# A change to a kernel

A Trainium2 kernel in raw Bass. Each change is traced through the code before it is run; then its result is given, and at the end why.

## The inputs

The reference program's inputs, by name, type and shape:

~~~text
dense_ctx: float32 [1024, 16]
ids: int32 [1024, 32]
tbl_0: float32 [1250, 64]
tbl_1: float32 [12500, 64]
tbl_2: float32 [12500, 64]
tbl_3: float32 [125000, 64]
tbl_4: float32 [125000, 64]
tbl_5: float32 [12500, 64]
tbl_6: float32 [125000, 64]
tbl_7: float32 [1250, 64]
tbl_8: float32 [1000, 64]
tbl_9: float32 [12500, 64]
tbl_10: float32 [1000, 64]
tbl_11: float32 [12500, 64]
tbl_12: float32 [1250, 64]
tbl_13: float32 [1000, 64]
tbl_14: float32 [12500, 64]
tbl_15: float32 [1250, 64]
tbl_16: float32 [1000, 64]
tbl_17: float32 [12500, 64]
tbl_18: float32 [1000, 64]
tbl_19: float32 [1250, 64]
tbl_20: float32 [1250, 64]
tbl_21: float32 [1000, 64]
tbl_22: float32 [1000, 64]
tbl_23: float32 [12500, 64]
tbl_24: float32 [1000, 64]
tbl_25: float32 [1250, 64]
tbl_26: float32 [1250, 64]
tbl_27: float32 [1250, 64]
tbl_28: float32 [1000, 64]
tbl_29: float32 [1000, 64]
tbl_30: float32 [1000, 64]
tbl_31: float32 [1000, 64]
W_top1: float32 [208, 512]
b_top1: float32 [512]
W_top2: float32 [512, 256]
b_top2: float32 [256]
W_top3: float32 [256, 1]
L0_rec_W1: float32 [128, 1024]
L0_rec_b1: float32 [128]
L0_rec_W2: float32 [128, 2048]
L0_rec_b2: float32 [128]
~~~

## The kernel

This version passes the check below. Lines that stand in the diff are not repeated here, as marked.

~~~python
import concourse.bass as bass
from concourse import mybir
from contextlib import ExitStack
B = 1024
F = 32
D = 64
O = 128
H = 64
DENSE = 16
HID1, HID2 = 512, 256
M1, M2 = HID1 // 128, HID2 // 128
P = 128
CB = 8
N = CB * D
CHUNKS = B // CB
PAIRS = CHUNKS // 2
BT = B // P
GS = P // F
PAIR_GATHERS = 2 * CB // GS
ROW = B * D + 1024
SH = P // F
HALF = F // 2
REM = 2 * HALF
# ... lines 24 to 30 stand in the diff
    i32 = mybir.dt.int32
    ALU = mybir.AluOpType
    ACT = mybir.ActivationFunctionType
    ctx = ExitStack()
    with ctx:
        def sb(name, shape, dt=fp32):
            return ctx.enter_context(nc.sbuf_tensor(name, shape, dt))
        def ps(name, shape):
            return ctx.enter_context(nc.psum_tensor(name, shape, fp32))
        def sem(name):
            return ctx.enter_context(nc.semaphore(name))
        emb = nc.dram_tensor("emb_rows", [2 * F, ROW], fp32, kind="Internal")
        ids_n = sb("ids_n", [PAIRS, GS, PAIR_GATHERS, F], i32)
# ... lines 44 to 71 stand in the diff
        wt1a = sb("wt1a", [P, HID1])
        wt1b = sb("wt1b", [P, HID1])
        wt2 = sb("wt2", [P, HID1 // P, HID2])
        wt3 = sb("wt3", [P, HID2 // P])
        bt1 = sb("bt1", [P, HID1 // P])
        bt2 = sb("bt2", [P, HID2 // P])
# ... lines 78 to 87 stand in the diff
        w2staged = pfar[:, 0, :, :]
        w1staged = pfar[:, 1, 0, :]
        hid1 = [pnear[:, 0, :, :], pnear[:, 1, :, :]]
        hid2 = [prod1[:, 2 * h:2 * h + 2, :] for h in range(2)]
        w1_in = sem("w1_in")
        w2_in = sem("w2_in")
        small_in = sem("small_in")
        top_in = sem("top_in")
        ids_in = sem("ids_in")
        ids_float = sem("ids_float")
        ids_turned = sem("ids_turned")
        idx_all_ready = sem("idx_all_ready")
        idx_ready = sem("idx_ready")
        lookups_begun = sem("lookups_begun")
        rows_gathered = sem("rows_gathered")
        emb_stored = sem("emb_stored")
        top_zero = sem("top_zero")
        ident_zero = sem("ident_zero")
        ident_ready = sem("ident_ready")
        w1_step = sem("w1_step")
        w1_staged = sem("w1_staged")
        w1_second = sem("w1_second")
        w2_wide = sem("w2_wide")
# ... lines 111 to 128 stand in the diff
        z1_ready = sem("z1_ready")
        z2_ready = sem("z2_ready")
        dense_placed = sem("dense_placed")
        top_mm = sem("top_mm")
        top_ready = sem("top_ready")
# ... lines 134 to 139 stand in the diff
        TOP_DMAS = 7
        def diagonals(wide, shift, row0=0):
            base = wide[:, 64 * row0 + shift:64 * row0 + shift + 1]
            return bass.AP(base.tensor, base.offset, [list(base.ap[0]), [SH, K1], [65, F], [1, SH]])
        def in_tiles(staged):
            return staged.rearrange("o (k i q) -> o k i q", k=K1, i=F)
        def columns(staged):
            return [staged[:, k * P:(k + 1) * P] for k in range(K1)]
        def flat(t):
            return t.rearrange("p k o -> p (k o)")
        W1_TURN = (columns(w1staged), P)
        REM_TURN = (w1rem, 3 * REM)
        FAR_TURNS = [(columns(w2staged[:, h, :]), P) for h in range(A2)]
        NEAR_TURNS = [(columns(w2staged[:, A2 + h, :]), P) for h in range(A2)]
# ... lines 154 to 166 stand in the diff
            nc.gpsimd.memset(ident[:, :], 0.0).then_inc(ident_zero, 1)
            pool.wait_ge(ident_zero, 1)
            nc.gpsimd.affine_select(out=ident[:, :], in_=ident[:, :], compare_op=ALU.not_equal, fill=1.0,
                                    base=0, pattern=[[-1, P]], channel_multiplier=1).then_inc(ident_ready, 1)
# ... lines 171 to 190 stand in the diff
                         ).then_inc(ids_in, 16)
            sp.dma_start(table_row[:, :], a["table_rows"]).then_inc(ids_in, 16)
            sp.dma_start(w1n, a["L0_rec_W1"]).then_inc(w1_in, 16)
            sp.dma_start(w2n, a["L0_rec_W2"]).then_inc(w2_in, 16)
# ... lines 195 to 205 stand in the diff
                    sp.dma_start(far[s][:, k, :], src).then_inc(far_in[s], 16)
            def load_rem(col):
# ... lines 208 to 228 stand in the diff
            sp.dma_start(wt1b[:, :], a["W_top1"][O - H:2 * O - H, :]).then_inc(top_in, 16)
            sp.dma_start(wt2[:, :, :], a["W_top2"].rearrange("(k p) n -> p k n", p=P)).then_inc(top_in, 16)
            with nc.allow_non_contiguous_dma(reason="short columns of biases"):
# ... lines 232 to 253 stand in the diff
            sp.wait_ge(y_stored, 16)
        @block.vector
        def _(dve):
            dve.wait_ge(ids_in, 32)
            nc.vector.tensor_copy(ids_f[:, :, :].rearrange("r g (f q) -> r g f q", q=GS),
                                  ids_n[:, :, :, :].rearrange("r q g f -> r g f q")).then_inc(ids_float, 1)
            dve.wait_ge(ids_turned, 1)
            nc.vector.tensor_scalar(idx_all[:, :, :], tp[0][:, 0:PAIR_GATHERS * PAIRS].rearrange(
                "p (g r) -> p g r", g=PAIR_GATHERS), table_row[:, :], None, ALU.add).then_inc(idx_all_ready, 1)
            dve.wait_ge(w1_in, 16)
            w1im = w1n.rearrange("o (i m) -> o i m", i=F)
            w1mi = w1n.rearrange("o (m i) -> o i m", i=F)
            wide1 = w1wide.rearrange("o (i m) -> o i m", m=2 * F)
            nc.vector.tensor_tensor(wide1[:, :, 0:F], w1im, w1mi, ALU.add)
            nc.vector.tensor_tensor(wide1[:, :, F:2 * F], w1im, w1mi, ALU.add)
            for u in range(2):
                last = nc.vector.memset(w1rem[u], 0.0)
            last.then_inc(w1_step, 1)
            dve.wait_ge(w1_step, 1)
            nc.vector.tensor_copy(w1wide[:, 0:65 * (F - 1) + 1:65], w1n[:, 0:(F + 1) * (F - 1) + 1:F + 1]).then_inc(w1_step, 1)
            w16 = w1wide[:, HALF:HALF + 65 * (HALF - 1) + 1:65]
            nc.vector.tensor_copy(w16hi[:, :], w16).then_inc(w1_step, 1)
            dve.wait_ge(w1_step, 3)
            nc.vector.tensor_copy(in_tiles(w1staged), diagonals(w1wide, 0)).then_inc(w1_staged, 1)
            for u in range(2):
                hi0, lo1, hi2 = (w1rem[u][:, b * REM + u:(b + 1) * REM:2] for b in range(3))
                nc.vector.tensor_copy(hi0, w16hi[:, :].bitcast(fp32))
                nc.vector.tensor_tensor(lo1, w16, w16hi[:, :].bitcast(fp32), ALU.subtract)
                last = nc.vector.tensor_copy(hi2, w16hi[:, :].bitcast(fp32))
            last.then_inc(w1_second, 1)
            dve.wait_ge(w2_in, 16)
            wide2 = w2wide.rearrange("o (h m) -> o h m", m=2 * F)
            nc.vector.tensor_copy(wide2[:, :, 0:F], w2n.rearrange("o (h m) -> o h m", m=F)).then_inc(w2_wide, 1)
            dve.wait_ge(w2_wide, 1)
            dve.wait_ge(w2_second, 1)
            for h in range(A2):
                last = nc.vector.tensor_copy(in_tiles(w2staged[:, h, :]), diagonals(w2wide, SH * K1, F * h))
            last.then_inc(far_staged, 1)
            dve.wait_ge(tp_filled, 1)
# ... lines 293 to 348 stand in the diff
            pe.wait_ge(ident_ready, 1)
            pe.wait_ge(ids_float, 1)
            for g in range(PAIR_GATHERS):
                mm = nc.tensor.transpose(tp[0][:, g * PAIRS:(g + 1) * PAIRS], ids_f[:, g, :],
                                         ident[0:PAIRS, 0:PAIRS])
            mm.then_inc(ids_turned, 1)
            pe.wait_ge(idx_all_ready, 1)
            def turn(n, sources, rows):
                if n >= 2:
                    pe.wait_ge(tp_copied, n - 1)
                for k, src in enumerate(sources):
                    mm = nc.tensor.transpose(tp[n % 2][0:rows, k * P:(k + 1) * P], src, ident[:, :])
                mm.then_inc(tp_filled, 1)
            pe.wait_ge(w1_staged, 1)
            turn(0, *W1_TURN)
            pe.wait_ge(w1_second, 1)
            turn(1, *REM_TURN)
            pe.wait_ge(far_staged, 1)
            for h in range(A2):
                turn(2 + h, *FAR_TURNS[h])
            pe.wait_ge(near_staged, 1)
            for h in range(A2):
                turn(4 + h, *NEAR_TURNS[h])
            pe.wait_ge(small_in, 16 * SMALL_DMAS)
            for h in range(2):
                turn(6 + h, *DENSE_TURNS[h])
            def layer1(s):
                for k in range(K1):
# ... lines 377 to 406 stand in the diff
            pe.wait_ge(z1_ready, CHUNKS)
            for h in range(2):
                cols = slice(h * N, (h + 1) * N)
                pe.wait_ge(z2_ready, (h + 1) * CHUNKS // 2)
                for m in range(M1):
                    n, mc = h * M1 + m, slice(m * P, (m + 1) * P)
                    if n >= len(top_acc):
                        pe.wait_ge(top_ready, n - len(top_acc) + 1)
                    acc = top_acc[n % len(top_acc)]
                    nc.tensor.matmul(acc[:, :], wt1a[:, mc], z1[:, cols], start=True, stop=False)
                    nc.tensor.matmul(acc[:, :], wt1b[:, mc], z2[:, cols], start=False, stop=True).then_inc(top_mm, 1)
            for h in range(2):
                for m in range(M2):
                    n = 2 * M1 + h * M2 + m
                    pe.wait_ge(top_ready, max((h + 1) * M1, n - len(top_acc) + 1))
                    for k in range(M1):
                        mm = nc.tensor.matmul(top_acc[n % len(top_acc)][:, :], wt2[:, k, m * P:(m + 1) * P],
                                              hid1[h][:, k, :], start=(k == 0), stop=(k == M1 - 1))
                    mm.then_inc(top_mm, 1)
            for h in range(2):
                pe.wait_ge(top_ready, 2 * M1 + (h + 1) * M2)
                for k in range(M2):
                    mm = nc.tensor.matmul(acc2[h][0:1, :], wt3[:, k:k + 1], hid2[h][:, k, :],
                                          start=(k == 0), stop=(k == M2 - 1))
                mm.then_inc(y_mm, 1)
        @block.scalar
        def _(act):
            def relu_sums(acc, bias, rows, z, c, ready):
                for b in range(CB):
                    cols = slice(b * D, (b + 1) * D)
                    ins = nc.scalar.activation(acc[rows, cols], acc[rows, cols], ACT.Relu, bias=bias[rows, :],
# ... lines 438 to 444 stand in the diff
                act.wait_ge(acc2_ready, c + 1)
                relu_sums(acc2[s], bias2, slice(0, P), z2, c, z2_ready)
            def remainder_hi(pair):
                act.wait_ge(rem_prod_ready, pair + 1)
                nc.scalar.copy(rem_parts[0:REM, :], rem_prod[:, :])
                nc.scalar.copy(rem_parts[REM:2 * REM, :], rem_prod[:, :]).then_inc(rem_hi_ready, 1)
            act.wait_ge(ident_ready, 1)
            nc.scalar.activation(y[0:1, 0:1], ident[0:1, 0:1], ACT.Relu)
            act.wait_ge(w2_in, 16)
            nc.scalar.copy(w2wide.rearrange("o (h m) -> o h m", m=2 * F)[:, :, F:2 * F],
                           w2n.rearrange("o (h m) -> o h m", m=F)).then_inc(w2_second, 1)
            act.wait_ge(w2_second, 1)
            act.wait_ge(w2_wide, 1)
            for h in range(A2):
                last = nc.scalar.copy(in_tiles(w2staged[:, A2 + h, :]), diagonals(w2wide, 0, F * h))
            last.then_inc(near_staged, 1)
            remainder_hi(0)
            act.wait_ge(small_in, 16 * SMALL_DMAS)
# ... lines 463 to 481 stand in the diff
            for layer, (ms, bias, hid) in enumerate(((M1, bt1, hid1), (M2, bt2, hid2))):
                for h in range(2):
                    for m in range(ms):
                        n = layer * 2 * M1 + h * ms + m
                        act.wait_ge(top_mm, n + 1)
                        nc.scalar.activation(hid[h][:, m, :], top_acc[n % len(top_acc)][:, :], ACT.Relu,
                                             bias=bias[:, m:m + 1]).then_inc(top_ready, 1)
            for h in range(2):
                act.wait_ge(y_mm, h + 1)
                nc.scalar.copy(y[0:1, h * N:(h + 1) * N], acc2[h][0:1, :]).then_inc(y_ready, 1)
def kernel(**inputs):
    import numpy as _np
    import concourse.bacc as _bacc
    from concourse import mybir as _mybir
    from concourse.bass_utils import run_bass_kernel_spmd as _run
    nc = _bacc.Bacc("TRN2", target_bir_lowering=False, num_devices=1)
    tables = [_np.asarray(inputs.pop(f"tbl_{f}")) for f in range(F)]
    first_row = _np.cumsum([0] + [t.shape[0] for t in tables[:-1]])
    inputs["tables"] = _np.concatenate(tables, axis=0)
    inputs["table_rows"] = _np.repeat(first_row.astype(_np.float32), GS)[:, None]
    arrays, aps = {}, {}
    for name, value in inputs.items():
        v = _np.ascontiguousarray(value)
        arrays[f"in_{name}"] = v
        aps[name] = nc.dram_tensor(f"in_{name}", v.shape, _mybir.dt.from_np(v.dtype), kind="ExternalInput").ap()
    aps["out"] = nc.dram_tensor("out_y", (B, 1), _mybir.dt.float32, kind="ExternalOutput").ap()
    build_dlrm(nc, aps)
    r = _run(nc, [arrays], core_ids=[0])
    return r.results[0]["out_y"]
~~~

## The check

Each version is built for the chip and then run in the instruction-level simulator with its race detector on. The run must end, and the outputs must be finite and agree with the reference within bounds. A version can fail by a data race, a semaphore race, a deadlock, NaN or inf, wrong values, a read of memory that it has not written, or a refusal by the build. The simulator fills memory that was never written with NaN and refuses most reads of bytes that still belong to an earlier tile. The race detector takes semaphore waits and drains, with what follows from them, as order. Queue order serves between TensorE's matmuls and transposes, except in the row-tile case below; on another engine it does not order a compute instruction's write after an earlier compute instruction's read, whatever the distance. It also counts as data races, when nothing orders them, two engines on one PSUM bank and 32-partition quadrant, reads included; two matmuls from different row tiles of one tiling mode into one bank and quadrant; and two Pool instructions in which different Q7 cores both read or both write the same 16 partitions, the cores being counted from each operand's start partition. A wait on an engine's compute instruction covers its earlier compute instructions. Most reads of SBUF or PSUM bytes last written under another tensor's name are refused, padding included.

## Change 1, to the kernel above

~~~diff
--- before.py
+++ after.py
@@ -24,7 +24,9 @@
 K1 = HALF // SH
 K2 = F // SH - K1
 A2 = H // F
-T = A2 * K1
+T_NEAR = A2 * K1
+T_SPLIT = T_NEAR + K2
+U = 6
 def build_dlrm(nc, a):
     fp32 = mybir.dt.float32
     fp32r = mybir.dt.float32r
@@ -44,28 +46,31 @@
         ids_f = sb("ids_f", [PAIRS, PAIR_GATHERS, F * GS])
         table_row = sb("table_row", [P, 1])
         idx_all = sb("idx_all", [P, PAIR_GATHERS, PAIRS], i32)
-        idx = sb("idx", [P, PAIR_GATHERS], i32)
-        gathered = sb("gathered", [P, PAIR_GATHERS, D])
+        idx = [sb(f"idx_{s}", [P, PAIR_GATHERS], i32) for s in range(3)]
+        gathered = [sb(f"gathered_{s}", [P, PAIR_GATHERS, D]) for s in range(3)]
         ident = sb("ident", [P, P])
         bias1 = sb("bias1", [P, 1])
         bias2 = sb("bias2", [P, 1])
         w1T = sb("w1T", [P, K1, O])
         w1remT = sb("w1remT", [3 * REM, 2, O], fp32r)
-        w2T = sb("w2T", [P, T, O])
-        w2nearT = sb("w2nearT", [P, T, O])
+        w2T = sb("w2T", [P, K2, O])
+        w2hi = sb("w2hi", [P, T_SPLIT, O], fp32r)
+        w2lo = sb("w2lo", [P, T_SPLIT, O], fp32r)
         w16hi = sb("w16hi", [P, HALF], fp32r)
         h0 = [sb(f"h0_{s}", [P, N]) for s in range(2)]
-        near = [sb(f"near_{s}", [P, K1, N]) for s in range(2)]
+        near = [sb(f"near_{s}", [P, K1, N]) for s in range(3)]
         far = [sb(f"far_{s}", [P, K2, N]) for s in range(2)]
         rem_a = sb("rem_a", [REM, N])
         rem_b = sb("rem_b", [REM, N])
         rem_prod = sb("rem_prod", [REM, N])
         rem_parts = sb("rem_parts", [3 * REM, N], fp32r)
         prod1 = sb("prod1", [P, K1, N])
-        x1 = [sb(f"x1_{s}", [H, N]) for s in range(2)]
-        x1rep = [sb(f"x1rep_{s}", [P, A2, N]) for s in range(2)]
+        x1 = sb("x1", [H, N])
+        x1rep = sb("x1rep", [P, A2, N])
         pnear = sb("pnear", [P, A2, K1, N])
         pfar = sb("pfar", [P, A2, K2, N])
+        phi = sb("phi", [P, T_SPLIT, N], fp32r)
+        plo = sb("plo", [P, T_SPLIT, N], fp32r)
         z1 = sb("z1", [P, B])
         z2 = sb("z2", [P, B])
         dense_n = sb("dense_n", [P, BT, DENSE])
@@ -78,10 +83,11 @@
         y = sb("y", [1, B])
         acc1 = [ps(f"acc1_{s}", [P, N]) for s in range(2)]
         acc2 = [ps(f"acc2_{s}", [P, N]) for s in range(2)]
-        tp = [ps(f"tp_{s}", [P, N]) for s in range(2)]
+        x1p = [ps(f"x1p_{s}", [P, A2 * N]) for s in range(2)]
+        tp = [x1p[1][:, h * N:(h + 1) * N] for h in range(2)]
         top_acc = [acc1[0], acc1[1], tp[0], tp[1]]
-        w1n = near[1][:, 0:2, :].rearrange("o a n -> o (a n)")
-        w1rem = [near[1][:, 2, 3 * REM * u:3 * REM * (u + 1)] for u in range(2)]
+        w1n = near[2][:, 0:2, :].rearrange("o a n -> o (a n)")
+        w1rem = [near[2][:, 2, 3 * REM * u:3 * REM * (u + 1)] for u in range(2)]
         w2n = far[1][:, :, :].rearrange("o a n -> o (a n)")
         w1wide = prod1[:, :, :].rearrange("o a n -> o (a n)")
         w2wide = pnear[:, :, :, :].rearrange("o a k n -> o (a k n)")
@@ -111,18 +117,27 @@
         w2_second = sem("w2_second")
         far_staged = sem("far_staged")
         near_staged = sem("near_staged")
+        part_hi = sem("part_hi")
         tp_filled = sem("tp_filled")
         tp_copied = sem("tp_copied")
-        near_in = [sem(f"near_in_{s}") for s in range(2)]
+        near_in = [sem(f"near_in_{s}") for s in range(3)]
         far_in = [sem(f"far_in_{s}") for s in range(2)]
-        x1rep_in = [sem(f"x1rep_in_{s}") for s in range(2)]
+        x1rep_in = sem("x1rep_in")
+        x1p_ready = sem("x1p_ready")
         rem_in = sem("rem_in")
         rem_prod_ready = sem("rem_prod_ready")
         rem_hi_ready = sem("rem_hi_ready")
+        rem_lo_ready = sem("rem_lo_ready")
         p1_ready = sem("p1_ready")
         pnear_ready = sem("pnear_ready")
         pfar_ready = sem("pfar_ready")
-        pnear_used = sem("pnear_used")
+        hi_near_ready = sem("hi_near_ready")
+        hi_far_ready = sem("hi_far_ready")
+        lo_near_ready = sem("lo_near_ready")
+        lo_far_ready = sem("lo_far_ready")
+        hi_near_used = sem("hi_near_used")
+        far_used = sem("far_used")
+        lo_used = sem("lo_used")
         acc1_ready = sem("acc1_ready")
         acc2_ready = sem("acc2_ready")
         x1_ready = sem("x1_ready")
@@ -134,6 +149,7 @@
         y_mm = sem("y_mm")
         y_ready = sem("y_ready")
         y_stored = sem("y_stored")
+        GATHERS = 16 * PAIR_GATHERS
         STORES = 16 * 2
         LOADS = 16 * (1 + K1)
         SMALL_DMAS = 3
@@ -154,13 +170,18 @@
         DENSE_TURNS = [([dense_n[:, 4 * h + t, :] for t in range(4)], DENSE) for h in range(2)]
         N_TURNS = 2 + len(FAR_TURNS) + len(NEAR_TURNS) + len(DENSE_TURNS)
         def software_pipeline(eng, step):
-            step(0, 0, 0, True, False)
-            step(1, 0, 1, True, False)
-            with eng.Fori(1, PAIRS - 1) as pair:
-                step(2 * pair, pair, 0, False, False)
-                step(2 * pair + 1, pair, 1, False, False)
-            step(CHUNKS - 2, PAIRS - 1, 0, False, True)
-            step(CHUNKS - 1, PAIRS - 1, 1, False, True)
+            for c in range(U):
+                step(c, 0, c, c)
+            turns = CHUNKS // U - 1
+            with eng.Fori(1, turns) as turn:
+                for u in range(U):
+                    step(turn * U + u, turn, u, None)
+            for c in range(turns * U, CHUNKS):
+                step(c, c // U, c % U, c)
+        def within(at, ahead):
+            return at is None or at + ahead < CHUNKS
+        def begun(at):
+            return at is None or at > 0
         block = ctx.enter_context(nc.Block())
         @block.gpsimd
         def _(pool):
@@ -171,20 +192,41 @@
             nc.gpsimd.memset(wt1a[0:H, :], 0.0)
             nc.gpsimd.memset(z1[0:H, :], 0.0).then_inc(top_zero, 1)
             pool.wait_ge(idx_all_ready, 1)
-            with pool.Fori(0, PAIRS) as pair:
-                nc.gpsimd.tensor_copy(idx[:, :].unsqueeze(2), idx_all[:, :, bass.ds(pair, 1)]).then_inc(idx_ready, 1)
+            def place_idx(pair, s):
+                nc.gpsimd.tensor_copy(idx[s][:, :].unsqueeze(2), idx_all[:, :, bass.ds(pair, 1)]).then_inc(idx_ready, 1)
                 pool.wait_ge(idx_ready, pair + 1)
                 pool.sem_inc(lookups_begun, 1)
+            def gather(g, s):
+                nc.gpsimd.indirect_dma_start(
+                    out=gathered[s][:, g, :], out_offset=None, in_=a["tables"],
+                    in_offset=bass.IndirectOffsetOnAxis(ap=idx[s][:, g:g + 1], axis=0)).then_inc(rows_gathered, 16)
+            for pair in range(3):
+                place_idx(pair, pair)
                 for g in range(PAIR_GATHERS):
-                    nc.gpsimd.indirect_dma_start(
-                        out=gathered[:, g, :], out_offset=None, in_=a["tables"],
-                        in_offset=bass.IndirectOffsetOnAxis(ap=idx[:, g:g + 1], axis=0)).then_inc(rows_gathered, 16)
-                pool.wait_ge(rows_gathered, 16 * PAIR_GATHERS * pair + 16 * PAIR_GATHERS)
-                at = pair * (2 * N)
-                for f0 in (0, F):
-                    dst = bass.AP(emb, f0 * ROW + at, [[ROW, F], [PAIR_GATHERS * D, GS], [1, PAIR_GATHERS * D]])
-                    pool.dma_start(dst, gathered[:, :, :]).then_inc(emb_stored, 16)
-                pool.wait_ge(emb_stored, STORES * pair + STORES)
+                    gather(g, pair)
+            def step(c, turn, u, at):
+                pair, odd = turn * (U // 2) + u // 2, u % 2
+                if not odd and within(at, 2):
+                    pool.wait_ge(rem_in, 32 * pair + 64)
+                    pool.wait_ge(rem_lo_ready, pair + 1)
+                    nc.gpsimd.tensor_tensor(rem_prod[:, :], rem_a[:, :], rem_b[:, :], ALU.mult).then_inc(rem_prod_ready, 1)
+                if within(at, 2):
+                    pool.wait_ge(acc1_ready, c + 2)
+                    pool.wait_ge(near_in[(u + 2) % 3], LOADS * (turn * (U // 3)) + LOADS * ((u + 2) // 3 + 1))
+                    nc.gpsimd.tensor_tensor(prod1[:, :, :], near[(u + 2) % 3][:, :, :],
+                                            h0[odd][:, :].unsqueeze(1).to_broadcast([P, K1, N]), ALU.mult
+                                            ).then_inc(p1_ready, 1)
+                if not odd and within(at, 2):
+                    pool.wait_ge(rem_hi_ready, pair + 2)
+                    nc.gpsimd.tensor_tensor(rem_parts[2 * REM:3 * REM, :], rem_prod[:, :],
+                                            rem_parts[0:REM, :].bitcast(fp32), ALU.subtract).then_inc(rem_lo_ready, 1)
+                if within(at, 7 - odd):
+                    if not odd:
+                        pool.wait_ge(emb_stored, STORES * pair + STORES)
+                        place_idx(pair + 3, u // 2)
+                    for g in range(2 * odd, 2 * odd + 2):
+                        gather(g, u // 2)
+            software_pipeline(pool, step)
         @block.sync
         def _(sp):
             sp.dma_start(ids_n[:, :, :, :], a["ids"].rearrange("(r q g) f -> r q g f", q=GS, g=PAIR_GATHERS)
@@ -195,11 +237,11 @@
             sp.dma_start(bias1[:, :], a["L0_rec_b1"].rearrange("(p one) -> p one", one=1)).then_inc(small_in, 16)
             sp.dma_start(bias2[:, :], a["L0_rec_b2"].rearrange("(p one) -> p one", one=1)).then_inc(small_in, 16)
             sp.dma_start(dense_n[:, :, :], a["dense_ctx"].rearrange("(t p) c -> p t c", p=P)).then_inc(small_in, 16)
-            def load_near(col, s):
-                sp.dma_start(h0[s][:, :], bass.AP(emb, col, [[ROW, F], [0, SH], [1, N]])).then_inc(near_in[s], 16)
+            def load_near(col, s2, s3):
+                sp.dma_start(h0[s2][:, :], bass.AP(emb, col, [[ROW, F], [0, SH], [1, N]])).then_inc(near_in[s3], 16)
                 for k in range(K1):
                     src = bass.AP(emb, SH * k * ROW + col, [[ROW, F], [ROW, SH], [1, N]])
-                    sp.dma_start(near[s][:, k, :], src).then_inc(near_in[s], 16)
+                    sp.dma_start(near[s3][:, k, :], src).then_inc(near_in[s3], 16)
             def load_far(col, s):
                 for k in range(K2):
                     src = bass.AP(emb, SH * (K1 + k) * ROW + col, [[ROW, F], [ROW, SH], [1, N]])
@@ -208,21 +250,33 @@
                 for t, f0 in ((rem_a, 0), (rem_b, HALF)):
                     src = bass.AP(emb, f0 * ROW + col, [[ROW, HALF], [N, 2], [1, N]])
                     sp.dma_start(t[:, :], src).then_inc(rem_in, 16)
-            def replicate_x1(s):
+            def replicate_x1():
                 for h in range(A2):
-                    src = x1[s][F * h:F * (h + 1), :].unsqueeze(1).to_broadcast([F, SH, N])
-                    sp.dma_start(x1rep[s][:, h, :], src).then_inc(x1rep_in[s], 16)
+                    src = x1[F * h:F * (h + 1), :].unsqueeze(1).to_broadcast([F, SH, N])
+                    sp.dma_start(x1rep[:, h, :], src).then_inc(x1rep_in, 16)
+            def store_rows(pair, s):
+                sp.wait_ge(rows_gathered, GATHERS * pair + GATHERS)
+                for f0 in (0, F):
+                    dst = bass.AP(emb, f0 * ROW + pair * (2 * N), [[ROW, F], [PAIR_GATHERS * D, GS], [1, PAIR_GATHERS * D]])
+                    sp.dma_start(dst, gathered[s][:, :, :]).then_inc(emb_stored, 16)
+            store_rows(0, 0)
             sp.wait_ge(emb_stored, STORES)
             load_rem(0)
-            load_near(0, 0)
+            load_near(0, 0, 0)
             load_far(0, 0)
-            sp.wait_ge(tp_copied, 2)
-            load_near(N, 1)
+            load_near(N, 1, 1)
+            store_rows(1, 1)
+            sp.wait_ge(x1_ready, 1)
+            replicate_x1()
             sp.wait_ge(w2_wide, 1)
             sp.wait_ge(w2_second, 1)
             load_far(N, 1)
-            sp.wait_ge(x1_ready, 1)
-            replicate_x1(0)
+            sp.wait_ge(emb_stored, 2 * STORES)
+            sp.wait_ge(rem_prod_ready, 1)
+            load_rem(2 * N)
+            sp.wait_ge(tp_copied, 2)
+            sp.wait_ge(p1_ready, 1)
+            load_near(2 * N, 0, 2)
             sp.wait_ge(top_zero, 1)
             sp.dma_start(wt1a[0:DENSE, :], a["W_top1"][2 * O - H:2 * O - H + DENSE, :]).then_inc(top_in, 16)
             sp.dma_start(wt1a[H:P, :], a["W_top1"][0:O - H, :]).then_inc(top_in, 16)
@@ -232,22 +286,25 @@
                 sp.dma_start(wt3[:, :], a["W_top3"].rearrange("(k p) one -> p (k one)", p=P)).then_inc(top_in, 16)
                 sp.dma_start(bt1[:, :], a["b_top1"].rearrange("(k p) -> p k", p=P)).then_inc(top_in, 16)
                 sp.dma_start(bt2[:, :], a["b_top2"].rearrange("(k p) -> p k", p=P)).then_inc(top_in, 16)
-            def step(c, pair, s, first, last):
-                if not last:
-                    if s == 0:
-                        sp.wait_ge(emb_stored, STORES * pair + 2 * STORES)
+            def step(c, turn, u, at):
+                pair, odd = turn * (U // 2) + u // 2, u % 2
+                if within(at, 1):
+                    sp.wait_ge(x1_ready, c + 2)
+                    sp.wait_ge(x1p_ready, c + 1)
+                    replicate_x1()
+                if odd and within(at, 3):
+                    sp.wait_ge(emb_stored, STORES * pair + 3 * STORES)
+                    sp.wait_ge(rem_prod_ready, pair + 2)
+                    load_rem((c + 3) * N)
+                if within(at, 3):
                     sp.wait_ge(pnear_ready, c + 1)
-                    load_near((c + 2) * N, s)
-                    if s == 0:
-                        load_rem((c + 2) * N)
-                if not (last and s == 1):
-                    sp.wait_ge(x1_ready, c + 2)
-                    if not (first and s == 0):
-                        sp.wait_ge(pfar_ready, c)
-                    replicate_x1(1 - s)
-                if not last:
+                    sp.wait_ge(p1_ready, c + 2)
+                    load_near((c + 3) * N, 1 - odd, u % 3)
+                if within(at, 2):
                     sp.wait_ge(pfar_ready, c + 1)
-                    load_far((c + 2) * N, s)
+                    load_far((c + 2) * N, odd)
+                if not odd and within(at, 5):
+                    store_rows(pair + 2, (u // 2 + 2) % 3)
             software_pipeline(sp, step)
             sp.wait_ge(y_ready, 2)
             sp.dma_start(a["out"].rearrange("b one -> one b"), y[:, :]).then_inc(y_stored, 16)
@@ -293,56 +350,57 @@
             nc.vector.tensor_copy(flat(w1T[:, :, :]), tp[0][:, 0:K1 * P]).then_inc(tp_copied, 1)
             dve.wait_ge(tp_filled, 2)
             nc.vector.tensor_copy(flat(w1remT[:, :, :]), tp[1][0:3 * REM, 0:2 * P]).then_inc(tp_copied, 1)
-            for h in range(A2):
-                dve.wait_ge(tp_filled, 3 + h)
-                nc.vector.tensor_copy(flat(w2T[:, K2 * h:K2 * (h + 1), :]), tp[h][:, :]).then_inc(tp_copied, 1)
-            for h in range(A2):
-                dve.wait_ge(tp_filled, 5 + h)
-                nc.vector.tensor_copy(flat(w2nearT[:, K1 * h:K1 * (h + 1), :]), tp[h][:, :]).then_inc(tp_copied, 1)
+            dve.wait_ge(tp_filled, 3)
+            nc.vector.tensor_copy(flat(w2T[:, :, :]), tp[0][:, :]).then_inc(tp_copied, 1)
+            for h in range(T_SPLIT // K1):
+                hi, lo = (flat(w[:, K1 * h:K1 * (h + 1), :]) for w in (w2hi, w2lo))
+                dve.wait_ge(tp_filled, 4 + h)
+                nc.vector.tensor_copy(hi, tp[1 - h % 2][:, :]).then_inc(part_hi, 1)
+                dve.wait_ge(part_hi, h + 1)
+                nc.vector.tensor_tensor(lo, tp[1 - h % 2][:, :], hi.bitcast(fp32), ALU.subtract).then_inc(tp_copied, 1)
             dve.wait_ge(top_zero, 1)
             for h in range(2):
                 dve.wait_ge(tp_filled, 7 + h)
                 last = nc.vector.tensor_copy(z1[0:DENSE, h * N:(h + 1) * N], tp[h][0:DENSE, :])
                 last.then_inc(tp_copied, 1)
             last = None
-            def remainder_products(pair):
-                dve.wait_ge(rem_in, 32 * pair + 32)
-                nc.vector.tensor_tensor(rem_prod[:, :], rem_a[:, :], rem_b[:, :], ALU.mult).then_inc(rem_prod_ready, 1)
-            def products1(pair, s):
-                dve.wait_ge(near_in[s], LOADS * pair + LOADS)
-                return nc.vector.tensor_tensor(prod1[:, :, :], near[s][:, :, :],
-                                               h0[s][:, :].unsqueeze(1).to_broadcast([P, K1, N]), ALU.mult)
-            def remainder_lo(pair):
-                dve.wait_ge(rem_hi_ready, pair + 1)
-                return nc.vector.tensor_tensor(rem_parts[2 * REM:3 * REM, :], rem_prod[:, :],
-                                               rem_parts[0:REM, :].bitcast(fp32), ALU.subtract)
-            remainder_products(0)
-            products1(0, 0)
-            remainder_lo(0).then_inc(p1_ready, 1)
+            def products1(s):
+                dve.wait_ge(near_in[s], LOADS)
+                nc.vector.tensor_tensor(prod1[:, :, :], near[s][:, :, :],
+                                        h0[s][:, :].unsqueeze(1).to_broadcast([P, K1, N]), ALU.mult).then_inc(p1_ready, 1)
+            dve.wait_ge(rem_in, 32)
+            nc.vector.tensor_tensor(rem_prod[:, :], rem_a[:, :], rem_b[:, :], ALU.mult).then_inc(rem_prod_ready, 1)
+            dve.wait_ge(rem_hi_ready, 1)
+            nc.vector.tensor_tensor(rem_parts[2 * REM:3 * REM, :], rem_prod[:, :],
+                                    rem_parts[0:REM, :].bitcast(fp32), ALU.subtract).then_inc(rem_lo_ready, 1)
+            products1(0)
             dve.wait_ge(acc1_ready, 1)
-            products1(0, 1).then_inc(p1_ready, 1)
+            products1(1)
             def products2(out, h0part, s, k):
                 return nc.vector.tensor_tensor(
                     out, h0part.unsqueeze(1).to_broadcast([P, A2, k, N]),
-                    x1rep[s][:, :, :].unsqueeze(2).to_broadcast([P, A2, k, N]), ALU.mult)
-            def step(c, pair, s, first, last):
-                begun = not (first and s == 0)
-                dve.wait_ge(x1rep_in[s], 16 * A2 * pair + 16 * A2)
-                if begun:
-                    dve.wait_ge(pnear_used, c)
-                products2(pnear[:, :, :, :], near[s][:, :, :], s, K1).then_inc(pnear_ready, 1)
-                dve.wait_ge(far_in[s], 16 * K2 * pair + 16 * K2)
-                if begun:
-                    dve.wait_ge(acc2_ready, c)
-                products2(pfar[:, :, :, :], far[s][:, :, :], s, K2).then_inc(pfar_ready, 1)
-                if not last:
-                    if s == 0:
-                        remainder_products(pair + 1)
-                    dve.wait_ge(acc1_ready, c + 2)
-                    done = products1(pair + 1, s)
-                    if s == 0:
-                        done = remainder_lo(pair + 1)
-                    done.then_inc(p1_ready, 1)
+                    x1p[s][:, :].rearrange("p (a n) -> p a n", a=A2).unsqueeze(2).to_broadcast([P, A2, k, N]), ALU.mult)
+            def low(parts, whole):
+                return nc.vector.tensor_tensor(plo[:, parts, :], whole.rearrange("p a k n -> p (a k) n"),
+                                               phi[:, parts, :].bitcast(fp32), ALU.subtract)
+            def step(c, turn, u, at):
+                odd = u % 2
+                dve.wait_ge(x1p_ready, c + 1)
+                dve.wait_ge(near_in[u % 3], LOADS * (turn * (U // 3)) + LOADS * (u // 3 + 1))
+                if begun(at):
+                    dve.wait_ge(lo_near_ready, c)
+                products2(pnear[:, :, :, :], near[u % 3][:, :, :], odd, K1).then_inc(pnear_ready, 1)
+                dve.wait_ge(far_in[odd], 16 * K2 * (turn * (U // 2)) + 16 * K2 * (u // 2 + 1))
+                if begun(at):
+                    dve.wait_ge(lo_far_ready, c)
+                    dve.wait_ge(far_used, c)
+                products2(pfar[:, :, :, :], far[odd][:, :, :], odd, K2).then_inc(pfar_ready, 1)
+                dve.wait_ge(hi_near_ready, c + 1)
+                if begun(at):
+                    dve.wait_ge(lo_used, c)
+                low(slice(0, T_NEAR), pnear[:, :, :, :]).then_inc(lo_near_ready, 1)
+                dve.wait_ge(hi_far_ready, c + 1)
+                low(slice(T_NEAR, T_SPLIT), pfar[:, 0:1, :, :]).then_inc(lo_far_ready, 1)
             software_pipeline(dve, step)
         @block.tensor
         def _(pe):
@@ -377,30 +435,42 @@
                     nc.tensor.matmul(acc1[s][:, :], w1T[:, k, :], prod1[:, k, :], start=(k == 0), stop=False)
                 nc.tensor.matmul(acc1[s][:, :], w1remT[:, s, :], rem_parts[:, :],
                                  start=False, stop=True).then_inc(acc1_ready, 1)
-            def layer2_far(s):
-                for t in range(T):
-                    mm = nc.tensor.matmul(acc2[s][:, :], w2T[:, t, :], pfar[:, t // K2, t % K2, :],
-                                          start=False, stop=(t == T - 1))
-                mm.then_inc(acc2_ready, 1)
-            def layer2_near(c, s):
-                pe.wait_ge(pnear_ready, c + 1)
-                for t in range(T):
-                    mm = nc.tensor.matmul(acc2[s][:, :], w2nearT[:, t, :], pnear[:, t // K1, t % K1, :],
-                                          start=(t == 0), stop=False)
-                mm.then_inc(pnear_used, 1)
-            pe.wait_ge(p1_ready, 1)
-            layer1(0)
-            def step(c, pair, s, first, last):
-                if not first:
+            def high(s, parts):
+                for t in parts:
+                    nc.tensor.matmul(acc2[s][:, :], w2lo[:, t, :], phi[:, t, :], start=(t == 0), stop=False)
+                    mm = nc.tensor.matmul(acc2[s][:, :], w2hi[:, t, :], phi[:, t, :], start=False, stop=(t == T_SPLIT - 1))
+                return mm
+            def low(s, parts):
+                for t in parts:
+                    mm = nc.tensor.matmul(acc2[s][:, :], w2hi[:, t, :], plo[:, t, :], start=False, stop=False)
+                return mm
+            def whole(s):
+                for k in range(K2):
+                    mm = nc.tensor.matmul(acc2[s][:, :], w2T[:, k, :], pfar[:, 1, k, :], start=False, stop=False)
+                return mm
+            pe.wait_ge(rem_lo_ready, 1)
+            for c in range(2):
+                pe.wait_ge(p1_ready, c + 1)
+                layer1(c)
+            def step(c, turn, u, at):
+                pair, odd = turn * (U // 2) + u // 2, u % 2
+                pe.wait_ge(hi_near_ready, c + 1)
+                if at is None or at >= 2:
                     pe.wait_ge(z2_ready, c - 1)
-                layer2_near(c, s)
-                if not (last and s == 1):
-                    pe.wait_ge(p1_ready, c + 2)
-                    if not (first and s == 0):
-                        pe.wait_ge(z1_ready, c)
-                    layer1(1 - s)
+                high(odd, range(0, T_NEAR)).then_inc(hi_near_used, 1)
+                if within(at, 2):
+                    pe.wait_ge(p1_ready, c + 3)
+                    pe.wait_ge(rem_lo_ready, pair + 2)
+                    pe.wait_ge(z1_ready, c + 1)
+                    layer1(odd)
                 pe.wait_ge(pfar_ready, c + 1)
-                layer2_far(s)
+                whole(odd).then_inc(far_used, 1)
+                pe.wait_ge(lo_near_ready, c + 1)
+                low(odd, range(0, T_NEAR))
+                pe.wait_ge(lo_far_ready, c + 1)
+                low(odd, range(T_NEAR, T_SPLIT)).then_inc(lo_used, 1)
+                pe.wait_ge(hi_far_ready, c + 1)
+                high(odd, range(T_NEAR, T_SPLIT)).then_inc(acc2_ready, 1)
             software_pipeline(pe, step)
             pe.wait_ge(top_in, 16 * TOP_DMAS)
             pe.wait_ge(tp_copied, N_TURNS)
@@ -438,7 +508,7 @@
                                                accum_out=z[rows, bass.ds(c * CB + b, 1)])
                 ins.then_inc(ready, 1)
             def hidden1(s):
-                nc.scalar.activation(x1[s][:, :], acc1[s][0:H, :], ACT.Relu, bias=bias1[0:H, :]).then_inc(x1_ready, 1)
+                nc.scalar.activation(x1[:, :], acc1[s][0:H, :], ACT.Relu, bias=bias1[0:H, :]).then_inc(x1_ready, 1)
             def direct1(c, s):
                 relu_sums(acc1[s], bias1, slice(H, P), z1, c, z1_ready)
             def direct2(c, s):
@@ -463,19 +533,37 @@
             act.wait_ge(acc1_ready, 1)
             hidden1(0)
             direct1(0, 0)
-            def step(c, pair, s, first, last):
-                begun = not (first and s == 0)
-                if not (last and s == 1):
+            def copy_x1rep(s):
+                nc.scalar.copy(x1p[s][:, :], x1rep[:, :, :].rearrange("p a n -> p (a n)")).then_inc(x1p_ready, 1)
+            act.wait_ge(x1rep_in, 16 * A2)
+            copy_x1rep(0)
+            def step(c, turn, u, at):
+                pair, odd = turn * (U // 2) + u // 2, u % 2
+                if within(at, 1):
                     act.wait_ge(acc1_ready, c + 2)
-                    if begun:
-                        act.wait_ge(x1rep_in[1 - s], 16 * A2 * (pair + s))
-                    hidden1(1 - s)
-                if begun:
-                    direct2(c - 1, 1 - s)
-                if s == 0 and not last:
+                    act.wait_ge(x1rep_in, 16 * A2 * c + 16 * A2)
+                    hidden1(1 - odd)
+                if not odd and within(at, 2):
                     remainder_hi(pair + 1)
-                if not (last and s == 1):
-                    direct1(c + 1, 1 - s)
+                act.wait_ge(pnear_ready, c + 1)
+                if begun(at):
+                    act.wait_ge(hi_near_used, c)
+                nc.scalar.copy(phi[:, 0:T_NEAR, :], pnear[:, :, :, :].rearrange("p a k n -> p (a k) n")).then_inc(hi_near_ready, 1)
+                if within(at, 1):
+                    act.wait_ge(x1rep_in, 16 * A2 * c + 32 * A2)
+                    if begun(at):
+                        act.wait_ge(pfar_ready, c)
+                    else:
+                        act.wait_ge(tp_copied, N_TURNS)
+                    copy_x1rep(1 - odd)
+                act.wait_ge(pfar_ready, c + 1)
+                if begun(at):
+                    act.wait_ge(acc2_ready, c)
+                nc.scalar.copy(phi[:, T_NEAR:T_SPLIT, :], pfar[:, 0, :, :]).then_inc(hi_far_ready, 1)
+                if begun(at):
+                    direct2(c - 1, 1 - odd)
+                if within(at, 1):
+                    direct1(c + 1, 1 - odd)
             software_pipeline(act, step)
             direct2(CHUNKS - 1, 1)
             act.wait_ge(top_in, 16 * TOP_DMAS)
~~~

### Trace

1. The hunks in order.
 - Constants: `T` becomes `T_NEAR` = 8 and `T_SPLIT` = 12, `U` = 6. K1 = 4, K2 = 4, A2 = 2, CHUNKS = 128.
 - SBUF: three `idx`, `gathered` and `near` slots; `w2T` is cut to 4 tiles; `w2hi`, `w2lo`, `phi`, `plo` are added; `x1` and `x1rep` become single.
 - PSUM: `x1p` takes four banks, and `tp` is the two halves of `x1p[1]`. `w1n` and `w1rem` move to `near[2]`.
 - Semaphores for high and low parts are added, and `near_in` becomes three.
 - `software_pipeline` unrolls by six.
 - Pool: three gathers ahead, `prod1`, `rem_prod` and the remainder's low part.
 - SP: stores and loads move to new distances.
 - DVE: the turned W2 tiles are copied and split; `products2` reads `x1p`; `low` is added.
 - PE: `high`, `low` and `whole` replace the two layer-2 routines.
 - ACT: `copy_x1rep` and the two `phi` copies.

2. Space. PSUM: `acc1` 2, `acc2` 2, `x1p` 4, so 8 banks exactly. SBUF per partition: near 24576, far 16384, phi and plo 49152, pnear and pfar 32768, prod1 8192, W2 weights 14336, and the rest about 51 KB, giving about 196.8 KB. The Trainium skill's SBUF page leaves about 208 KiB (212992 bytes). It fits.

3. Pipeline. `turns` = 128 // 6 - 1 = 20. The prologue does c = 0..5, the loop turns 1..19 do c = 6..119, the tail does 120..127. The largest lookahead in the loop is 119 + 7 = 126 < 128, so `within(None, ...)` returning true is sound.

4. near slots. `load_near((c + 3) * N, 1 - odd, u % 3)` overwrites `near[c % 3]` and the other `h0`. Readers are `products2` of c (`pnear_ready` c+1) and `products1` of c and of c+1 (`p1_ready` c+2); all are waited for. Count for chunk c+2 in Pool: at c = 7 (turn 1, u = 1) slot 0, 80·2 + 80·2 = 320. Chunk 9 is the fourth load of slot 0, 4·80 = 320. Closed. The first load into `near[2]` waits `tp_copied` 2, after the last `w1rem` turn.

5. Remainder. At c = 0 Pool waits `rem_in` 64 and `rem_lo_ready` 1, then writes `rem_prod`. ACT's `remainder_hi(1)` follows `acc1_ready` 2, so PE has read the old `rem_parts` in both layer-1 groups. PE waits `rem_lo_ready` pair + 2 for the next pair. No overwrite is left unordered.

6. x1. `hidden1` of c+1 waits for `x1rep_in` 32c + 32, so the earlier replication has read `x1`. `replicate_x1` waits `x1p_ready` c+1. At c = 0 the copy into `x1p[1]` waits `tp_copied` 8, which is 2 + 1 + 3 + 2 and equals `N_TURNS`. Later copies wait `pfar_ready` c, the end of the DVE reads of that slot. `products2` has one PSUM and one SBUF tensor input, which is legal.

7. Split products. The near `phi` is rewritten after `hi_near_used` c and `pnear_ready` c+1; DVE passes its own `lo_near_ready` c wait before the latter, so its `phi` read is done. The far `phi` waits `acc2_ready` c and `pfar_ready` c+1, which follows `lo_far_ready` c. `plo` waits `lo_used` c. `pfar` waits `far_used` c and `lo_far_ready` c, and `hi_far_ready` was met before that. No race here.

8. Deadlock? At step c PE needs `p1_ready` c+3, from Pool's step c, which needs `acc1_ready` c+2 from PE's step c-1, and near loads from SP's step c-1. ACT's `x1rep` wait needs SP's step c, which needs `x1_ready` c+2 signalled earlier in the same ACT step. PE's last waits are on lo and hi parts that need, among others, `pfar_ready` and `lo_used` c or `acc2_ready` c. No cycle appears.

9. Turned weights. The PE block is unchanged: `turn(2 + h, *FAR_TURNS[h])`, then `turn(4 + h, *NEAR_TURNS[h])`, into `tp[n % 2]`. So turn 2 is far 0 in `tp[0]`, turn 3 far 1 in `tp[1]`, turn 4 near 0 in `tp[0]`, turn 5 near 1 in `tp[1]`. The new DVE code takes `tp_filled` 3 and copies `tp[0]` to `w2T`: far 0. Then h = 0, 1, 2 read `tp[1]`, `tp[0]`, `tp[1]` at counts 4, 5, 6: `w2hi[0:4]` = far 1, `w2hi[4:8]` = near 0, `w2hi[8:12]` = near 1. Buffers and counts agree, so nothing stalls or races.

10. Do the multiplications use that order? `phi[:, 0:T_NEAR, :]` is `pnear` as (a k): tiles 0..3 near with a = 0, tiles 4..7 near with a = 1, tiles 8..11 `pfar[:, 0]`. `high` multiplies tile t by `w2hi[:, t]` and `w2lo[:, t]`, and `low` multiplies it by `w2hi[:, t]`. So near a = 0 meets far 1 weights, near a = 1 meets near 0, far a = 0 meets near 1. `whole` multiplies `w2T` (far 0) by `pfar[:, 1, k, :]`, which is a = 1.

11. Could staging have been permuted to match? `FAR_TURNS` and `NEAR_TURNS` are ascending in h. The staging lines `diagonals(w2wide, SH * K1, F * h)` for `w2staged[:, h, :]` and `diagonals(w2wide, 0, F * h)` for `w2staged[:, A2 + h, :]` are printed and unchanged. `replicate_x1` still puts x1 rows F·h into half h. The old pairing, `w2T` tile t with `pfar[:, t // K2, t % K2]`, confirms a = h. The needed order is far 1, near 0, near 1, far 0; none of the four blocks matches. Every `acc2` sum is wrong but finite.

12. Gather semaphore. Twelve gathers raise `rows_gathered` before anything is consumed, and SP waits for 64 of 192. The Trainium skill's DMA page warns that DMAs in flight sharing a semaphore can fill one another's count. `store_rows(0, 0)` could thus pass before `gathered_0` has landed. The gathers share one Pool queue; whether the detector orders them is not settled by the printed text, so a race report remains possible. `emb_stored` has one batch in flight at a time.

13. Weighing. The mispaired W2 tiles are certain on every schedule and reach `z2` for every chunk, then the output. The shared `rows_gathered` is a possible earlier report. No deadlock, space fault or unwritten read was found. The forecast is a run that ends with finite, wrong outputs.

Verdict before the run: it gives wrong values (chance of passing: 4 in 100).

### Result

The version failed with a semaphore race.

~~~text
SemaphoreRace: SP (I-401) waits for semaphore $110 rows_gathered >= 64, which can be met by Pool (I-65) (incremented it to 16), Pool (I-68) (incremented it to 32), Pool (I-71) (incremented it to 48), Pool (I-74) (incremented it to 64) and also by Pool (I-80) (incremented it to 80), Pool (I-83) (incremented it to 96), Pool (I-86) (incremented it to 112), Pool (I-89) (incremented it to 128): on hardware the wait may pass after either.
~~~

## Trying a fix

Step 12 found this: SP (I-401) waits `rows_gathered` ($110) >= 64 for Pool I-65 to I-74, while I-80 to I-89 share the count. A semaphore per slot closes it without delaying gathers. Steps 9 to 11's misordered W2 turns are mended too.

~~~diff
--- before.py
+++ after.py
@@ -106,5 +106,5 @@
         idx_ready = sem("idx_ready")
         lookups_begun = sem("lookups_begun")
-        rows_gathered = sem("rows_gathered")
+        rows_gathered = [sem(f"rows_gathered_{s}") for s in range(3)]
         emb_stored = sem("emb_stored")
         top_zero = sem("top_zero")
@@ -200,5 +200,5 @@
                 nc.gpsimd.indirect_dma_start(
                     out=gathered[s][:, g, :], out_offset=None, in_=a["tables"],
-                    in_offset=bass.IndirectOffsetOnAxis(ap=idx[s][:, g:g + 1], axis=0)).then_inc(rows_gathered, 16)
+                    in_offset=bass.IndirectOffsetOnAxis(ap=idx[s][:, g:g + 1], axis=0)).then_inc(rows_gathered[s], 16)
             for pair in range(3):
                 place_idx(pair, pair)
@@ -255,10 +255,10 @@
                     src = x1[F * h:F * (h + 1), :].unsqueeze(1).to_broadcast([F, SH, N])
                     sp.dma_start(x1rep[:, h, :], src).then_inc(x1rep_in, 16)
-            def store_rows(pair, s):
-                sp.wait_ge(rows_gathered, GATHERS * pair + GATHERS)
+            def store_rows(pair, s, turn):
+                sp.wait_ge(rows_gathered[s], GATHERS * turn + GATHERS)
                 for f0 in (0, F):
                     dst = bass.AP(emb, f0 * ROW + pair * (2 * N), [[ROW, F], [PAIR_GATHERS * D, GS], [1, PAIR_GATHERS * D]])
                     sp.dma_start(dst, gathered[s][:, :, :]).then_inc(emb_stored, 16)
-            store_rows(0, 0)
+            store_rows(0, 0, 0)
             sp.wait_ge(emb_stored, STORES)
             load_rem(0)
@@ -266,5 +266,5 @@
             load_far(0, 0)
             load_near(N, 1, 1)
-            store_rows(1, 1)
+            store_rows(1, 1, 0)
             sp.wait_ge(x1_ready, 1)
             replicate_x1()
@@ -305,5 +305,5 @@
                     load_far((c + 2) * N, odd)
                 if not odd and within(at, 5):
-                    store_rows(pair + 2, (u // 2 + 2) % 3)
+                    store_rows(pair + 2, (u // 2 + 2) % 3, turn + (u // 2 + 2) // 3)
             software_pipeline(sp, step)
             sp.wait_ge(y_ready, 2)
@@ -423,9 +423,9 @@
             turn(1, *REM_TURN)
             pe.wait_ge(far_staged, 1)
-            for h in range(A2):
-                turn(2 + h, *FAR_TURNS[h])
+            turn(2, *FAR_TURNS[1])
             pe.wait_ge(near_staged, 1)
             for h in range(A2):
-                turn(4 + h, *NEAR_TURNS[h])
+                turn(3 + h, *NEAR_TURNS[h])
+            turn(5, *FAR_TURNS[0])
             pe.wait_ge(small_in, 16 * SMALL_DMAS)
             for h in range(2):
~~~

Each slot's next gathers follow the `emb_stored` wait, hence SP's wait on that slot. Pair p's count is 64 * (p // 3 + 1), which the new turn argument gives. Turns far 1, near 0, near 1, far 0 now match `w2T` and the three blocks of `w2hi`, with unchanged buffers and counts. Two more semaphores are needed. A second hidden race or the rounding of the split products against the bounds remains the risk; the other counts recount cleanly. Chance of passing: 83 in 100.

The patched version failed with a data race.

~~~text
RaceCondition: Serialization hazard (Pool instruction with Q7 core 4 writing SBUF partitions 64-79 then Pool instruction with Q7 core 0 writing SBUF partitions 64-79): the earlier instruction is Pool instruction #26 and engine Pool is only synchronized with Pool instructions through #25 when the current instruction issues; two Q7 cores both reading, or both writing, the same 16 SBUF partitions at the same time can corrupt data and hang the Pool engine (seen on trn2 hardware). Make the Pool engine wait for the earlier instruction's completion before it issues the current one.
Earlier instruction:
I-110 :  PL TensorTensor wait:S[near_in_2]>=80 out=[dt.float32@prod1_set:[[2048, 128], [1, 2048]]] in=[dt.float32@near_2_set:[[2048, 128], [1, 2048]], dt.float32@h0_0_set:[[512, 128], [0, 4], [1, 512]]] op=AluOpType.mult  update:S[p1_ready]++1
Current instruction:
[cut]
~~~

### A second try, on top of the first

The `rows_gathered` race no longer shows; this hazard, hidden by it, now does. Pool I-110 writes `prod1` from partition 0, so core 4 writes partitions 64-79. The current instruction is cut; it is likely the remainder subtraction, the next Pool compute line at c = 0, whose output `rem_parts[2 * REM:3 * REM, :]` starts at 64, where core 0 writes. Pool waits only `rem_hi_ready` between them, which does not cover I-110. The change set this off by moving both to Pool. The next `place_idx` writes all partitions after only `emb_stored`: the same slip in reverse. A repair needs two completion waits. DVE's two products and Pool's c + 1 give `p1_ready` c + 3; the subtraction of pair + 1 gives `rem_lo_ready` pair + 2.

~~~diff
--- before.py
+++ after.py
@@ -219,6 +219,8 @@
                 if not odd and within(at, 2):
                     pool.wait_ge(rem_hi_ready, pair + 2)
+                    pool.wait_ge(p1_ready, c + 3)
                     nc.gpsimd.tensor_tensor(rem_parts[2 * REM:3 * REM, :], rem_prod[:, :],
                                             rem_parts[0:REM, :].bitcast(fp32), ALU.subtract).then_inc(rem_lo_ready, 1)
+                    pool.wait_ge(rem_lo_ready, pair + 2)
                 if within(at, 7 - odd):
                     if not odd:
~~~

Both neighbours of the shifted write are now separated from it by completion waits, so no two Q7 cores can write partitions 64-79 together. Both waits count an instruction that Pool has already issued, so they add no cycle. At c = 0 the counts are 3 and 2, and they advance by two and one per pair. The remaining risk is another hidden fault further on or numerical error beyond the bounds. Chance of passing: 87 in 100.

The patched version passed the check.

The run confirms both Pool waits together with the slot semaphores and the W2 order, but none of them alone; it was not run on a chip. The patch cures both races and keeps three gathers ahead. It gives up overlap of the subtraction with the `prod1` product before it and with `place_idx` after it. The `rem_lo_ready` wait could instead stand just before `place_idx(pair + 3, u // 2)`.

## Why change 1 failed

The deciding rule is in the message and in the Trainium skill's DMA page: two DMAs in flight on one semaphore can fill each other's count, and nothing orders DMAs across the 16 engines. Among DMAs in flight on one semaphore, an uncounted increment is safe only when ordered after the wait or after the increments that the wait counted. Before the change Pool waited for each pair's full count before it went on. By that page a chip could be harmed too: the store can send rows that have not landed to `emb`.

The second run's rule comes from its message and the check: two Q7 cores must not both read, or both write, the same 16 partitions at once, the cores being counted from each operand's start partition. The Trainium skill's GPSIMD page adds that consecutive Pool instructions are no barrier between the cores. Before the change both operations ran on DVE.

The trace in hindsight. Step 12 found the cause, but step 13 ranked it below the W2 order as merely "possible". Step 12 left open whether the one Pool queue orders the gathers. The DMA page it cited says it does not: the 16 engines finish independently. Twelve gathers against a first wait of 64, with no completion wait between pairs, made the race certain from the printed code.

Steps 9 to 11 were right, by the code, about a second fault in the order of the turned tiles. Wrong values from it were not run. The patched version reorders the turns and passed.

Step 5's "No overwrite is left unordered" holds for the remainder's buffers, but neither it nor any other step counted Q7 cores. `rem_parts[2 * REM:3 * REM, :]` starts at partition 64, so cores 0 and 1 write 64 to 95, which cores 4 and 5 write in the `prod1` product just before. The second run stopped on that clash at partitions 64-79: its current instruction is cut, but core 0 writing 64-79 means an output that starts at 64, and of the Pool lines printed after I-110's only this subtraction has one. The forecast of the first try allowed for "A second hidden race" without naming it. The opposite pairing, the subtraction followed by `place_idx`, was mended before any run reported it.

Step 3 miscounted the largest lookahead: `within(at, 7 - odd)` gives 118 + 7 or 119 + 6, both 125, not 126. Its conclusion stands, as 125 is below 128.

To carry over. When a change lets several batches of DMAs be in flight where one was before, check whether an intermediate wait on their shared semaphore can be met by a later batch's increments. It can, unless those increments are ordered after the wait or after the increments that the wait counts; a shared issuing queue does not order the increments. When work moves to Pool, count the Q7 cores from each operand's start partition, and put a completion wait or an explicit drain between any two Pool instructions, adjacent or not, in which different cores would both read or both write the same 16 partitions, unless waits or drains already order them.
